# A change to a kernel

A Trainium2 kernel in raw Bass for eight cores. Each change is traced through the code before it is run; then its result is given, and at the end why.

## The inputs

From the reference program:

~~~python
kernel_name = 'mk_adj_seq_d4_adj_r2_3fea8d'
~~~

The reference program's inputs, by name, type and shape, before any split over the cores:

~~~text
x: float32 [8, 1024, 256]
adj: int32 [8, 1024, 1024]
L0_gnn_ln1_g: float32 [256]
L0_gnn_ln1_b: float32 [256]
L0_gnn_ln2_g: float32 [256]
L0_gnn_ln2_b: float32 [256]
L0_gnn_wq: float32 [256, 256]
L0_gnn_bq: float32 [256]
L0_gnn_wk: float32 [256, 256]
L0_gnn_bk: float32 [256]
L0_gnn_wv: float32 [256, 256]
L0_gnn_bv: float32 [256]
L0_gnn_wo: float32 [256, 256]
L0_gnn_bo: float32 [256]
L0_gnn_w1: float32 [256, 1024]
L0_gnn_b1: float32 [1024]
L0_gnn_w2: float32 [1024, 256]
L0_gnn_b2: float32 [256]
L1_gnn_W: float32 [512, 256]
L1_gnn_b: float32 [256]
L1_gnn_gamma: float32 [256]
L1_gnn_beta: float32 [256]
L2_gnn_Wq: float32 [256, 256]
L2_gnn_Wk: float32 [256, 256]
L2_gnn_Wv: float32 [256, 256]
L2_gnn_Wo: float32 [256, 256]
L2_gnn_bo: float32 [256]
L2_gnn_gamma: float32 [256]
L2_gnn_beta: float32 [256]
L3_gnn_Wq: float32 [2, 128, 256]
L3_gnn_bq: float32 [2, 128]
L3_gnn_Wk: float32 [2, 128, 256]
L3_gnn_bk: float32 [2, 128]
L3_gnn_Wc: float32 [2, 256, 256]
L3_gnn_ln_g: float32 [2, 256]
L3_gnn_ln_b: float32 [2, 256]
~~~

## The kernel

This version passes the check below. Parts that the changes do not touch are left out, as marked.

~~~python
import concourse.bass as bass
from concourse import mybir
from contextlib import ExitStack
F32 = mybir.dt.float32
F32R = mybir.dt.float32r
I32 = mybir.dt.int32
ALU = mybir.AluOpType
ACT = mybir.ActivationFunctionType
P = 128
D = 256
DC = D // P
BIG = 1.0e30
EPS = 1.0e-5
TURNED_BEFORE = 6
DV = D + 2
class Preload:
    def __init__(self, nc, ctx, N, w1, w2, w_fold, w_dir, gamma, beta, b1, b2):
        self.mask = ctx.enter_context(nc.sbuf_tensor("mask", [P, N // P, N], F32))
# ... lines 19 to 24 left out
        self.col = ctx.enter_context(nc.sbuf_tensor("mlp_col", [P, 2, DC], F32))
# ... lines 26 to 43 left out
class FirstNorm:
    def __init__(self, nc, ctx, x, z, tiles):
        def sb(name, shape):
            return ctx.enter_context(nc.sbuf_tensor(f"first_{name}", shape, F32))
        self.x, self.z, self.tiles = x, z, tiles
        self.stats, self.mean_var, self.c = sb("stats", [P, tiles, 6]), sb("mean_var", [P, tiles, 2]), sb("c", [P, 4, tiles])
        self.stats_part, self.stats_done, self.c_part, self.c_done, self.z_done = (
            nc.alloc_semaphore(name=f"first_{n}") for n in ("stats_part", "stats_done", "c_part", "c_done", "z_done"))
    def statistics(self, dve, t):
        dve.bn_stats(self.stats[:, t, :], self.x[:, t, :]).then_inc(self.stats_part, 1)
    def aggregate(self, dve):
        dve.wait_ge(self.stats_part, self.tiles)
        for t in range(self.tiles):
            dve.bn_aggr(self.mean_var[:, t, :], self.stats[:, t, :]).then_inc(self.stats_done, 1)
    def constants(self, pool, small):
        half, minus, eps = (small[:, k:k + 1].to_broadcast([P, self.tiles]) for k in range(3))
        pool.wait_ge(self.stats_done, self.tiles)
        pool.tensor_tensor(self.c[:, 0, :], self.mean_var[:, :, 1], eps, ALU.add).then_inc(self.c_part, 1)
        pool.wait_ge(self.c_part, 1)
        pool.tensor_tensor(self.c[:, 1, :], self.c[:, 0, :], half, ALU.pow).then_inc(self.c_part, 1)
        pool.wait_ge(self.c_part, 2)
        pool.tensor_tensor(self.c[:, 3, :], self.mean_var[:, :, 0], self.c[:, 1, :], ALU.mult).then_inc(self.c_part, 1)
        pool.wait_ge(self.c_part, 3)
        pool.tensor_tensor(self.c[:, 2, :], self.c[:, 3, :], minus, ALU.mult).then_inc(self.c_done, 1)
# ... lines 68 to 71 left out
class AttentionWeights:
    def __init__(self, nc, ctx, tag, wq, wk, wv, wo, bq, bk, bo, gamma, beta, score_scale, preload=None):
        def sb(name, shape, dt=F32):
            return ctx.enter_context(nc.sbuf_tensor(f"{tag}_{name}", shape, dt))
        self.folded = wo is not None
        self.sources, self.bq, self.bk, self.bo, self.gamma, self.beta = [wq, wk, wv] + [wo] * self.folded, bq, bk, bo, gamma, beta
        self.score_scale = score_scale
        self.preload = preload
        self.raw = preload.w_fold if preload else [sb(f"w_raw{i}", [P, DC, w.shape[1]]) for i, w in enumerate(self.sources)]
        QW = D if self.folded else P
        self.wq, self.wv = ([sb(f"{n}_{part}", [P, DC, w], F32R) for part in ("hi", "lo")] for n, w in (("wq", QW), ("wv", D)))
# ... lines 83 to 87 left out
            self.wk = [sb(f"wk_{part}", [P, DC, P], F32R) for part in ("hi", "lo")]
# ... lines 89 to 103 left out
    def fold(self, pe, j, m, banks):
# ... lines 105 to 109 left out
    def vector(self, dve, piece, banks=None):
        if piece == 0:
            dve.wait_ge(self.w_in, 16 * self.loads)
            if self.folded:
                for j in range(2):
                    dve.wait_ge(self.w_ps, j + 1)
                    dve.tensor_scalar(self.w_fold[j][:], banks[j][:].rearrange("p (c n) -> p c n", c=DC),
                                      self.score_scale if j == 0 else 1.0, None, ALU.mult).then_inc(self.w_part, 1)
            else:
                dve.tensor_scalar(self.raw[0][:], self.raw[0][:], self.score_scale, None, ALU.mult).then_inc(self.w_part, 1)
                dve.tensor_scalar(self.bqk[:, 0:1], self.bqk[:, 0:1], self.score_scale, None, ALU.mult).then_inc(self.w_part, 1)
        else:
            pairs = ([(self.w_fold[0], self.wq), (self.w_fold[1], self.wv)] if self.folded else
                     [(self.raw[0], self.wq), (self.raw[1], self.wk), (self.raw[2], self.wv)])
            full, (hi, lo) = pairs[piece - 1]
            dve.wait_ge(self.w_part, 2 * piece)
            dve.tensor_copy(hi[:], full[:]).then_inc(self.w_part, 1)
            dve.wait_ge(self.w_part, 2 * piece + 1)
            dve.tensor_tensor(lo[:], full[:], hi[:].bitcast(F32), ALU.subtract).then_inc(self.w_part, 1)
def attention_layers(nc, consts, direction, x_in, x_other, out, stored, mask, xT, qT, v, weights, N):
    T = N // P
    HALF = 512
    L = len(weights)
    RING = 3
    QC = [DC if w.folded else 1 for w in weights]
    order = []
    for w, qc in zip(weights, QC):
        q0, q1 = ([("Q", h, m) for m in range(qc)] for h in range(2))
        k0, k1 = ([("K", h, 0)] * (not w.folded) for h in range(2))
        order.append([("X", 0), ("X", 1), ("X", 2)] + q0 + k0 + [("V", 0), ("V", 1), ("X", 3), ("V", 2)] + k1 + q1 + [("V", 3)])
    order[0] = [("V", 1), ("X", 3), ("V", 2), ("Q", 1, 0), ("Q", 1, 1), ("V", 3)]
    base = [sum(len(o) for o in order[:l]) for l in range(L + 1)]
# ... lines 142 to 146 left out
    with nc.cleanup_on_exit(), ExitStack() as ctx:
        def sb(name, shape, dt=F32):
            return ctx.enter_context(nc.sbuf_tensor(f"att_{name}", shape, dt))
        def pb(name, shape):
            return ctx.enter_context(nc.psum_tensor(f"att_{name}", shape, F32))
        def sem(name):
            return nc.alloc_semaphore(name=f"att_{name}")
        ident, small = consts
        xT_hi, xT_lo = xT
# ... lines 156 to 167 stand in the diff
        ln_c = [sb(f"ln_c{j}", [P, 4]) for j in range(2)]
        ps_s = [pb("ps_s1", [P, N])]
        ps_p = pb("ps_p", [P, HALF])
        ps_o = pb("ps_o", [P, HALF])
        ps_s.insert(0, pb("ps_s0", [P, N]))
        ps_t = pb("ps_t", [P, N])
# ... lines 174 to 184 stand in the diff
        G = L * T
        @block.sync
        def _(sp):
            direction.sync(sp)
            sp.wait_ge(direction.new_done, T)
            for w in weights[1:]:
                w.sync(sp)
            out_t = out[0].rearrange("(t p) d -> t p d", p=P)
            for t in range(T):
                if t < T - 1:
                    sp.wait_ge(new_done, normed_by(G - T + t))
                else:
                    sp.wait_ge(last_done, L)
                sp.dma_start(out_t[t], xs[L % 2][:, t, :]).then_inc(stored, 16)
# ... lines 199 to 210 stand in the diff
                if g >= 2:
                    pool.wait_ge(normed, normed_by(g - 2))
                    if g % T == 1:
                        pool.wait_ge(last_done, g // T)
                pool.tensor_tensor(c[:, 0:1], mv[:, 1:2], small[:, 2:3], ALU.add).then_inc(rstd_part, 1)
                pool.wait_ge(rstd_part, 3 * g + 1)
                pool.tensor_tensor(c[:, 1:2], c[:, 0:1], small[:, 0:1], ALU.pow).then_inc(rstd_part, 1)
                pool.wait_ge(rstd_part, 3 * g + 2)
                pool.tensor_tensor(c[:, 3:4], mv[:, 0:1], c[:, 1:2], ALU.mult).then_inc(rstd_part, 1)
                pool.wait_ge(rstd_part, 3 * g + 3)
                pool.tensor_tensor(c[:, 2:3], c[:, 3:4], small[:, 1:2], ALU.mult).then_inc(rstd_done, 1)
            def affine(g):
                l, t = divmod(g, T)
                w, new = weights[l], xs[(l + 1) % 2][:, t, :]
                pool.wait_ge(normed, normed_by(g))
                pool.tensor_tensor(new, new, w.gamma_row[:], ALU.mult).then_inc(new_part, 1)
                pool.wait_ge(new_part, normed_by(g))
                pool.tensor_tensor(new, new, w.beta_row[:], ALU.add).then_inc(new_done, 1)
            direction.gpsimd(pool)
            for l, w in enumerate(weights):
                if w.folded:
# ... lines 232 to 241 stand in the diff
        @block.scalar
        def _(act):
            def high(l, i):
                kind, n, w = order[l][i], base[l] + i, weights[l]
                act.wait_ge(proj_full, n + 1)
                ps = bank(l, i)
                j, bias = kind[1], 0.0
                s = slice(j * HALF, (j + 1) * HALF)
                if kind[0] == "X":
                    dst, src = xT_hi[:, :, 2 * j * P:(2 * j + 2) * P], ps.rearrange("p (c n) -> p c n", c=DC)
                elif kind[0] == "Q":
                    dst, src, bias = qT_hi[:, kind[2], s], ps, 0.0 if w.folded else w.bqk[:, 0:1]
                elif kind[0] == "K":
                    dst, src, bias = kT[l][0][:, 0, s], ps, w.bqk[:, 1:2]
                else:
# ... lines 257 to 273 stand in the diff
                act.activation(xs[(l + 1) % 2][:, t, :], y[g % 2][:], ACT.Identity, bias=ln_c[g % 2][:, 2:3],
                               scale=ln_c[g % 2][:, 1:2]).then_inc(normed, 1)
            direction.scalar(act)
            for l in range(L):
# ... lines 278 to 287 stand in the diff
                        high(l + 1, g - end + EARLY)
        @block.tensor
        def _(pe):
            def three(out, l_hi, l_lo, r_hi, r_lo, n, last):
                pe.matmul(out, l_hi, r_hi, start=(n == 0), stop=False)
                pe.matmul(out, l_hi, r_lo, start=False, stop=False)
                return pe.matmul(out, l_lo, r_hi, start=False, stop=(n == last))
            def fill(l, i):
                kind, n, w, j = order[l][i], base[l] + i, weights[l], order[l][i][1]
                ps = bank(l, i)
                if n >= RING:
                    pe.wait_ge(proj_lo, n - RING + 1)
# ... lines 300 to 306 stand in the diff
                        pe.wait_ge(new_done, normed_by((l - 1) * T + 2 * j + 1))
                        if j == T // 2 - 1:
                            pe.wait_ge(last_done, l)
                    else:
                        pe.wait_ge(direction.new_done, T)
                    for c in range(DC):
                        for r in range(2):
                            mm = pe.transpose(ps[:, (2 * c + r) * P:(2 * c + r + 1) * P],
                                              xs[l % 2][:, 2 * j + r, c * P:(c + 1) * P], ident[:])
                elif kind[0] == "V":
                    if 2 * j >= TURNED_BEFORE or l > 0:
                        pe.wait_ge(proj_lo, place(l, ("X", j)))
                    for r in range(2):
                        ts = slice((2 * j + r) * P, (2 * j + r + 1) * P)
                        for c in range(DC):
                            mm = three(ps[:, r * D:(r + 1) * D], xT_hi[:, c, ts], xT_lo[:, c, ts], w.wv[0][:, c, :],
                                       w.wv[1][:, c, :], c, DC - 1)
                else:
                    if not w.folded:
                        pe.wait_ge(w.w_part, w.steps)
                    if 4 * j + 2 >= TURNED_BEFORE or l > 0:
                        pe.wait_ge(proj_lo, place(l, ("X", 2 * j + 1)))
                    matrix = w.wq if kind[0] == "Q" else w.wk
                    ws = slice(kind[2] * P, (kind[2] + 1) * P)
                    for c in range(DC):
                        mm = three(ps, matrix[0][:, c, ws], matrix[1][:, c, ws], xT_hi[:, c, s], xT_lo[:, c, s], c, DC - 1)
                mm.then_inc(proj_full, 1)
            def scores(g):
                l, t = divmod(g, T)
                if t == 0:
                    pe.wait_ge(proj_lo, max(place(l, kind) for kind in (("X",), ("K",), ("Q", 0))))
                if g >= 2:
                    pe.wait_ge(bias_used, g - 1)
                q = slice(t * P, (t + 1) * P)
                for h in range(2):
                    ks = slice(h * HALF, (h + 1) * HALF)
                    for c in range(QC[l]):
                        mm = three(ps_s[g % 2][:, ks], qT_hi[:, c, q], qT_lo[:, c, q], kT[l][0][:, c, ks], kT[l][1][:, c, ks],
                                   c, QC[l] - 1)
                mm.then_inc(score_full, 1)
# ... lines 347 to 371 stand in the diff
            for l in range(L):
                first, end = l * T, (l + 1) * T
                for i in range(EARLY if l else 0, len(order[l]) - 1):
                    fill(l, i)
                scores(first)
                fill(l, len(order[l]) - 1)
                scores(first + 1)
                turn(first)
                for g in range(first, end):
                    if g + 2 < end:
                        scores(g + 2)
                    if g + 1 < end:
                        turn(g + 1)
                    if g >= end - EARLY and l + 1 < L:
                        fill(l + 1, g - end + EARLY)
                    weigh(g)
# ... lines 388 to 396 stand in the diff
                dve.wait_ge(proj_hi, n + 1)
                ps = bank(l, i)
                j, bias = kind[1], None
                s = slice(j * HALF, (j + 1) * HALF)
                if kind[0] == "X":
                    s = slice(2 * j * P, (2 * j + 2) * P)
                    dst, src, hi = xT_lo[:, :, s], ps.rearrange("p (c n) -> p c n", c=DC), xT_hi[:, :, s]
                elif kind[0] == "Q":
                    dst, src, hi = qT_lo[:, kind[2], s], ps, qT_hi[:, kind[2], s]
                    bias = None if w.folded else w.bqk[:, 0:1]
                elif kind[0] == "K":
                    dst, src, hi, bias = kT[l][1][:, 0, s], ps, kT[l][0][:, 0, s], w.bqk[:, 1:2]
                else:
                    s = slice(2 * j, 2 * j + 2)
                    dst, src, hi = v_lo[:, s, 0:D], ps.rearrange("p (t n) -> p t n", n=D), v_hi[:, s, 0:D]
                if bias is None:
                    dve.tensor_tensor(dst, src, hi.bitcast(F32), ALU.subtract).then_inc(proj_lo, 1)
                else:
                    dve.scalar_tensor_tensor(dst, src, bias, hi.bitcast(F32), ALU.add, ALU.subtract).then_inc(proj_lo, 1)
# ... lines 416 to 455 stand in the diff
                w, row, new = weights[l], y[g % 2], xs[(l + 1) % 2][:, T - 1, :]
                dve.wait_ge(stats_done, g + 1)
                dve.scalar_tensor_tensor(row[:], row[:], mean_var[g % 2][:, 0:1], w.gamma_row[:], ALU.subtract, ALU.mult)\
                   .then_inc(last_part, 1)
                if l + 1 < L:
                    low(l + 1, EARLY)
                dve.wait_ge(last_part, l + 1)
                dve.wait_ge(rstd_part, 3 * g + 2)
                dve.scalar_tensor_tensor(new, row[:], ln_c[g % 2][:, 1:2], w.beta_row[:], ALU.mult, ALU.add).then_inc(last_done, 1)
            for l in range(L):
                first, end = l * T, (l + 1) * T
                for i in range(EARLY + 1 if l else 0, len(order[l]) - 1):
                    low(l, i)
                shift(first)
                low(l, len(order[l]) - 1)
                shift(first + 1)
                p_low(first)
                for g in range(first, end):
                    if g + 2 < end:
# ... lines 475 to 485 stand in the diff
                    if g == end - 2 and l + 1 < L:
                        low(l + 1, 0)
                    if l == 0 and g < weights[1].pieces:
                        for w in weights[1:]:
                            w.vector(dve, g)
# ... lines 491 to 497 stand in the diff
class Direction:
    def __init__(self, sync, gpsimd, scalar, tensor, vector, out_full, out_read, proj_lo, new_done, tiles):
        self.sync, self.gpsimd, self.scalar, self.tensor, self.vector = sync, gpsimd, scalar, tensor, vector
        self.out_full, self.out_read, self.proj_lo, self.new_done, self.tiles = out_full, out_read, proj_lo, new_done, tiles
def direction_layer(nc, tag, consts, started, nextT, nextQ, nextV, following, x_tok, x_new, adj, mask, adjT, w_parts, bias, gamma, beta, N):
    T = N // P
    XB, YB = T // 2, T
    NP = XB + YB
    RING = 4
    HALF = 512
    NEXT = TURNED_BEFORE // 2
    with ExitStack() as ctx:
        def sb(name, shape, dt=F32):
            return ctx.enter_context(nc.sbuf_tensor(f"{tag}_{name}", shape, dt))
        def pb(name, shape):
            return ctx.enter_context(nc.psum_tensor(f"{tag}_{name}", shape, F32))
# ... lines 514 to 517 left out
        ident, small = consts
        kind_const = sb("kind_const", [P, 2])
        xT_hi, xT_lo = nextQ
        y_hi, y_lo = sb("y_hi", [P, T, 2, DV], F32R), sb("y_lo", [P, T, 2, DV], F32R)
        off = [sb(f"off{j}", [P, T, P]) for j in range(2)]
        adj_sb = [sb(f"adj_sb{j}", [P, T, P], I32) for j in range(2)]
        kind1 = [sb(f"kind1_{j}", [P, T, P], F32R) for j in range(2)]
        kind2 = [sb(f"kind2_{j}", [P, T, P], F32R) for j in range(2)]
        cnt, inv = sb("cnt", [P, 2, 1]), sb("inv", [P, 2, 1])
        mean1, mean12, y = sb("mean1", [P, D]), sb("mean12", [P, D]), sb("y", [P, D])
        stats, mean_var, ln_c = sb("stats", [P, 6]), sb("mean_var", [P, 2]), sb("ln_c", [P, 4])
        ps_o = [pb("ps_o1", [P, 2, HALF])]
        ring = [pb(f"ring{i}", [P, HALF]) for i in range(RING)]
        ps_o.insert(0, pb("ps_o0", [P, 2, HALF]))
        mlp = started.mlp
        names = ("rows_in kind_const_made ones_made proj_full proj_hi proj_lo kind1_made kind2_part kind2_made out_full out_read "
                 "fin_part stats_done rstd_part rstd_done normed new_part new_done mask_made")
        (rows_in, kind_const_made, ones_made, proj_full, proj_hi, proj_lo, kind1_made, kind2_part, kind2_made, out_full, out_read,
         fin_part, stats_done, rstd_part, rstd_done, normed, new_part, new_done, mask_made) = (sem(n) for n in names.split())
# ... lines 537 to 551 left out
        def sync(sp):
# ... lines 553 to 558 left out
            sp.wait_ge(mlp.out_full, T)
# ... lines 560 to 562 left out
            sp.dma_start(mask[:, EARLY_MASKS:T, :].bitcast(I32), adj_t[:, EARLY_MASKS:T, :]).then_inc(mask_in, 16)
# ... lines 564 to 567 left out
        def gpsimd(pool):
            started.gpsimd(pool)
            pool.wait_ge(rows_in, 16 * 3)
            for t in range(T):
                pool.wait_ge(stats_done, t + 1)
                pool.tensor_tensor(ln_c[:, 0:1], mean_var[:, 1:2], small[:, 2:3], ALU.add).then_inc(rstd_part, 1)
                pool.wait_ge(rstd_part, 3 * t + 1)
                pool.tensor_tensor(ln_c[:, 1:2], ln_c[:, 0:1], small[:, 0:1], ALU.pow).then_inc(rstd_part, 1)
                pool.wait_ge(rstd_part, 3 * t + 2)
                pool.tensor_tensor(ln_c[:, 3:4], mean_var[:, 0:1], ln_c[:, 1:2], ALU.mult).then_inc(rstd_part, 1)
                pool.wait_ge(rstd_part, 3 * t + 3)
                pool.tensor_tensor(ln_c[:, 2:3], ln_c[:, 3:4], small[:, 1:2], ALU.mult).then_inc(rstd_done, 1)
                if t < T - 1:
                    pool.wait_ge(normed, t + 1)
                    pool.tensor_tensor(x_new[:, t, :], x_new[:, t, :], gamma_row[:], ALU.mult).then_inc(new_part, 1)
                    pool.wait_ge(new_part, t + 1)
                    pool.tensor_tensor(x_new[:, t, :], x_new[:, t, :], beta_row[:], ALU.add).then_inc(new_done, 1)
        def scalar(act):
            def high(n):
                ps, hi, _ = parts_of(n)
                act.wait_ge(proj_full, n + 1)
                act.activation(hi, ps, ACT.Identity).then_inc(proj_hi, 1)
            def make_kind2(t):
# ... lines 591 to 596 left out
                if t >= 2:
                    act.wait_ge(out_full, t - 1)
                act.activation(kind2[j][:], off[j][:], ACT.Relu, bias=kind_const[:, 1:2], scale=-1.0).then_inc(kind2_made, 1)
            def normalise(t):
                act.wait_ge(rstd_done, t + 1)
                act.activation(x_new[:, t, :], y[:], ACT.Identity, bias=ln_c[:, 2:3], scale=ln_c[:, 1:2]).then_inc(normed, 1)
# ... lines 603 to 615 left out
        def tensor(pe):
            def three(out, l_hi, l_lo, r_hi, r_lo, n, last):
                pe.matmul(out, l_hi, r_hi, start=(n == 0), stop=False)
                pe.matmul(out, l_hi, r_lo, start=False, stop=False)
                return pe.matmul(out, l_lo, r_hi, start=False, stop=(n == last))
            def turn(n, src, i):
# ... lines 622 to 625 left out
                mm.then_inc(proj_full, 1)
            def turn_next(i):
                pe.wait_ge(proj_lo, NP + i - RING + 1)
                pe.wait_ge(new_done, 2 * i + 2)
                turn(NP + i, x_new, i)
            def project_next(n):
                kind, j = PROJECTED_BEFORE[n - NP - NEXT][0], PROJECTED_BEFORE[n - NP - NEXT][-1]
                pe.wait_ge(proj_lo, max(n - RING + 1, NP + 2))
# ... lines 634 to 644 left out
                mm.then_inc(proj_full, 1)
            def aggregate(t):
                j = t % 2
                pe.wait_ge(kind1_made, t + 1)
                if t >= 2:
                    pe.wait_ge(out_read, t - 1)
                for d, kind in ((0, kind1), (1, kind2)):
                    if d == 1:
                        pe.wait_ge(kind2_made, t + 1)
                    for k in range(T):
                        if t == 0 and d == 0:
                            if k == 0:
                                pe.wait_ge(ones_made, 3)
                            pe.wait_ge(proj_lo, XB + k + 1)
                        pe.matmul(ps_o[j][:, d, 0:DV], kind[j][:, k, :], y_hi[:, k, d, :], start=(k == 0), stop=False)
                        mm = pe.matmul(ps_o[j][:, d, 0:DV], kind[j][:, k, :], y_lo[:, k, d, :], start=False, stop=(k == T - 1))
                mm.then_inc(out_full, 1)
# ... lines 662 to 688 left out
        def vector(dve):
            def low(n):
                ps, hi, lo = parts_of(n)
# ... lines 692 to 759 left out
class HeadsBias:
    def __init__(self, nc, ctx, tag, adj, N):
        def sb(name, shape, dt=F32):
            return ctx.enter_context(nc.sbuf_tensor(f"{tag}_{name}", shape, dt))
        self.N = N
        self.adj_t = adj[0].rearrange("(t p) m -> t p m", p=P)
        self.edges = [sb(f"edges{j}", [P, N]) for j in range(2)]
        self.bias = [sb(f"bias{j}", [P, N]) for j in range(2)]
# ... lines 768 to 775 left out
    def make_edges(self, act, g, part):
# ... lines 777 to 779 left out
        half = slice(part * self.N // 2, (part + 1) * self.N // 2)
# ... lines 781 to 787 left out
    for j, part in enumerate(order):
# ... lines 789 to 794 left out
def heads_project(nc, tag, consts, x_in, x_tok, qT, kT, q_stack, k_stack, qk_in, v, bias, g1, b1, wq, bq, wk, bk, wv, bv, N):
    T = N // P
    HALF = 512
# ... lines 798 to 800 left out
    HT = T // 2
    XQ = 4
# ... lines 803 to 807 left out
    with ExitStack() as ctx:
        def sb(name, shape, dt=F32):
            return ctx.enter_context(nc.sbuf_tensor(f"{tag}_{name}", shape, dt))
# ... lines 811 to 814 left out
        w_hi, w_lo = ([sb(f"w_{part}{i}", [P, DC, D], F32R) for i in (1, 2)] for part in ("hi", "lo"))
# ... lines 816 to 822 left out
        ident, small = consts
# ... lines 824 to 841 left out
        def sync(sp):
            for j in range(XQ):
                part = slice(j * T // XQ, (j + 1) * T // XQ)
# ... lines 845 to 858 left out
        def gpsimd(pool):
# ... lines 860 to 865 left out
            for j in range(2):
                half = slice(j * HT, (j + 1) * HT)
# ... lines 868 to 885 left out
        def low_part(dve, tile):
# ... lines 887 to 889 left out
            hi, lo = (qT, kT)[kind == "K"]
# ... lines 891 to 894 left out
        def three(pe, out, l_hi, l_lo, r_hi, r_lo, n, last):
            pe.matmul(out, l_hi, r_hi, start=(n == 0), stop=False)
            pe.matmul(out, l_hi, r_lo, start=False, stop=False)
            return pe.matmul(out, l_lo, r_hi, start=False, stop=(n == last))
# ... lines 899 to 916 left out
        def scalar(act):
            for i, vector in enumerate((g1, b1, bq, bk)):
                act.dma_start(vec_rows[:, i, :], vector.rearrange("(c p) -> c p", p=P)).then_inc(vec_in, 16)
            def normalise(j):
                act.wait_ge(rstd_done, j + 1)
                for t in range(j * HT, j * HT + HT // 2):
                    act.activation(z[:, t, :], x_tok[:, t, :], ACT.Identity, bias=ln_c[:, 2, t:t + 1],
                                   scale=ln_c[:, 1, t:t + 1]).then_inc(z_done_a, 1)
# ... lines 925 to 1087 left out
class HeadsBuffers:
    def __init__(self, nc, ctx, tag, N):
        def sb(name, shape, dt=F32):
            return ctx.enter_context(nc.sbuf_tensor(f"{tag}_{name}", shape, dt))
        T, NG = N // P, H // GROUP
        self.wo = sb("wo_raw", [P, DC, D]), sb("wo_hi", [P, DC, D], F32R), sb("wo_lo", [P, DC, D], F32R)
        self.bo_row = sb("bo_row", [P, D])
        self.score = [sb(f"score{i}", [P, N]) for i in range(3)]
        self.row_min = [sb(f"row_min{i}", [P, 1]) for i in range(3)]
        self.prob = [sb(f"prob{i}", [P, N]) for i in range(2)]
# ... lines 1098 to 1100 left out
        self.inv, self.att = sb("inv", [P, H, 1]), sb("att", [P, H, HD])
# ... lines 1102 to 1105 left out
def heads_and_mlp(nc, tag, consts, x_res, x_new, qT, kT, q_stack, k_stack, qk_in, v, bias, buffers, preload, first_norm, wo, bo,
                  fold, w_dir_parts, adj, first, N):
    T = N // P
    HALF = 512
    NG = H // GROUP
    STEPS = T * H
    LAST = STEPS - 1
    with ExitStack() as ctx:
        def sem(name):
            return nc.alloc_semaphore(name=f"{tag}_{name}")
        ident = consts[0]
        (wo_raw, wo_hi, wo_lo), bo_row, score, row_min, prob = buffers.wo, buffers.bo_row, buffers.score, buffers.row_min, buffers.prob
        sums, probT, outT, inv, att, (attT_hi, attT_lo) = buffers.sums, buffers.probT, buffers.outT, buffers.inv, buffers.att, buffers.attT
        with ExitStack() as banks:
            def pb(name, shape):
                return banks.enter_context(nc.psum_tensor(f"{tag}_{name}", shape, F32))
            ps_t = [pb(f"ps_t{i}", [P, HALF]) for i in (1, 2)]
            ps_s = [pb(f"ps_s{j}", [P, N]) for j in range(2)]
            ps_t = [pb("ps_t0", [P, HALF])] + ps_t
            ps_o = pb("ps_o", [P, 2, NG, P])
# ... lines 1126 to 1170 left out
        def scalar(act):
            def exps(n):
                act.wait_ge(taken, n + 1)
                if n >= 2:
                    act.wait_ge(turned, 2 * (n - 1))
                g, h = divmod(n, H)
                act.activation(prob[n % 2][:], score[n % 3][:], ACT.Exp, bias=row_min[n % 3][:], scale=-1.0,
                               accum_out=sums[g % 3][:, h:h + 1]).then_inc(exp_done, 1)
# ... lines 1179 to 1213 left out
        def tensor(pe):
            def three(out, l_hi, l_lo, r_hi, r_lo, n, last):
                pe.matmul(out, l_hi, r_hi, start=(n == 0), stop=False)
                pe.matmul(out, l_hi, r_lo, start=False, stop=False)
                return pe.matmul(out, l_lo, r_hi, start=False, stop=(n == last))
# ... lines 1219 to 1379 left out
class FeedForward:
    def __init__(self, nc, ctx, tag, consts, x_tok, x_out, preload, following, w_dir_parts, first_norm, adj, N):
        def sb(name, shape, dt=F32):
            return ctx.enter_context(nc.sbuf_tensor(f"{tag}_{name}", shape, dt))
        def pb(name, shape):
            return ctx.enter_context(nc.psum_tensor(f"{tag}_{name}", shape, F32))
        def sem(name):
            return nc.alloc_semaphore(name=f"{tag}_{name}")
        self.HALF = HALF = 512
        self.CT = CT = HALF // P
        self.NC = N // HALF
        self.preload, self.following, self.w_dir_parts, self.first_norm = preload, following, w_dir_parts, first_norm
        self.ident, self.small = consts
# ... lines 1393 to 1403 left out
        self.ps_o = [pb(f"ps_o{i}", [P, HALF]) for i in range(2)]
# ... lines 1405 to 1413 left out
        self.z_done, self.res_done, self.out_full, self.x_done, self.mask_made, self.table_loaded = (
            sem(n) for n in "z_done res_done out_full x_done mask_made table_loaded".split())
# ... lines 1416 to 1421 left out
    def gpsimd(self, pool):
        CT, ln_c, mean_var = self.CT, self.ln_c, self.mean_var
        half, minus, eps = (self.small[:, k:k + 1].to_broadcast([P, CT]) for k in range(3))
# ... lines 1425 to 1446 left out
    def w2_high_part(self, act, k):
        part = self.w2_half[k]
        act.activation(self.w2[0][:, part, :], self.preload.w2[:, part, :], ACT.Identity).then_inc(self.w2_high, 1)
    def split_high(self, act, c):
        col = self.preload.col
        for d in range(DC):
            act.wait_ge(self.z_full, DC * c + d + 1)
            act.activation(self.zT_parts[0][:, d, :], self.ps_z[:, d, :], ACT.Identity, bias=col[:, 1, d:d + 1],
                           scale=col[:, 0, d:d + 1]).then_inc(self.zT_high, 1)
    def scalar(self, act):
# ... lines 1457 to 1459 left out
        for c in range(self.NC):
            for f in range(FT):
# ... lines 1462 to 1465 left out
                act.activation(h[f % 2][:], self.ps_h[f % 2][:], ACT.Gelu, bias=self.preload.b1_col[:, f:f + 1]).then_inc(self.h_gelu, 1)
# ... lines 1467 to 1471 left out
            if c + 1 < self.NC:
                act.wait_ge(self.rstd_done, c + 1)
                for t in range(CT):
                    act.activation(self.z[:, t, :], self.x_c[c + 1][:, t, :], ACT.Identity, bias=ln_c[:, 2, t:t + 1],
                                   scale=ln_c[:, 1, t:t + 1]).then_inc(self.z_done, 1)
# ... lines 1477 to 1487 left out
    def tensor(self, pe):
        CT, ps_h, ps_o = self.CT, self.ps_h, self.ps_o
        (w1_hi, w1_lo), (w2_hi, w2_lo), (zT_hi, zT_lo), (h_hi, h_lo) = self.w1, self.w2, self.zT_parts, self.h_parts
        def three(out, l_hi, l_lo, r_hi, r_lo, n, last):
            pe.matmul(out, l_hi, r_hi, start=(n == 0), stop=False)
            pe.matmul(out, l_hi, r_lo, start=False, stop=False)
            return pe.matmul(out, l_lo, r_hi, start=False, stop=(n == last))
# ... lines 1495 to 1506 left out
        def output(c, t, f):
# ... lines 1508 to 1514 left out
            if f == FT - 1:
                mm.then_inc(self.out_full, 1)
# ... lines 1517 to 1530 left out
    def w1_low_part(self, dve, k):
        part = self.w1_half[k]
# ... lines 1533 to 1535 left out
    def w2_low_part(self, dve, k):
        part = self.w2_half[k]
# ... lines 1538 to 1540 left out
    def split_low(self, dve, c, d):
# ... lines 1542 to 1546 left out
        dve.tensor_scalar(zT[:, d, :], self.ps_z[:, d, :], col[:, 0, d:d + 1], col[:, 1, d:d + 1], ALU.mult, ALU.add).then_inc(self.zT_made, 1)
        dve.wait_ge(self.zT_made, n + 1)
        dve.tensor_tensor(zT_lo[:, d, :], zT[:, d, :], zT_hi[:, d, :].bitcast(F32), ALU.subtract).then_inc(self.zT_low, 1)
    def vector(self, dve):
        CT, NC, h, (h_hi, h_lo) = self.CT, self.NC, self.h, self.h_parts
        stats, mean_var, w_dir_parts, preload = self.stats, self.mean_var, self.w_dir_parts, self.preload
        self.w1_low_part(dve, 1)
        for c in range(NC):
            last = c == NC - 1
            for f in range(FT):
# ... lines 1557 to 1563 left out
                dve.tensor_tensor(h_lo[:, f, :], h[f % 2][:], h_hi[:, f, :].bitcast(F32), ALU.subtract).then_inc(self.h_low, 1)
                if n in (1, 3):
                    self.w2_low_part(dve, n // 2)
            if not last:
# ... lines 1568 to 1570 left out
                for t in range(CT):
                    dve.bn_aggr(mean_var[:, t, :], stats[:, t, :]).then_inc(self.stats_done, 1)
            dve.wait_ge(self.res_done, c + 1)
            for t in range(CT):
# ... lines 1575 to 1577 left out
                dve.wait_ge(self.out_full, CT * c + t + 1)
                dve.tensor_tensor(self.x_new[c][:, t, :], self.ps_o[t % 2][:, 0:D], self.x_c[c][:, t, :], ALU.add).then_inc(self.x_done, 1)
# ... lines 1580 to 1585 left out
                if last and t == 0:
                    dve.tensor_copy(w_dir_parts[0][:], preload.w_dir).then_inc(self.w_part, 1)
                if last and t == 1:
                    dve.wait_ge(self.w_part, 1)
                    dve.tensor_tensor(w_dir_parts[1][:], preload.w_dir, w_dir_parts[0][:].bitcast(F32), ALU.subtract).then_inc(self.w_part, 1)
                if last and t == 1:
                    self.low_following(dve)
                if last and 2 * t < EARLY_MASKS:
                    dve.wait_ge(self.mask_in[t], 16)
                    for m in (2 * t, 2 * t + 1):
                        make_mask(dve, preload.mask, m).then_inc(self.mask_made, 1)
def graph_net(nc, x, adj, adj_turned, ln1_g, ln1_b, ln2_g, ln2_b, wq0, bq0, wk0, bk0, wv0, bv0, wo0, bo0, w1, b1, w2, b2,
              w_dir, b_dir, gamma1, beta1, wq2, wk2, wv2, wo2, bo2, gamma2, beta2, wq3, bq3, wk3, bk3, wc3, gamma3, beta3,
              out):
    B, N, _ = x.shape
    out_stored = nc.alloc_semaphore(name="out_stored")
    T = N // P
    L, _, F = wq3.shape
    with ExitStack() as tokens:
        x_a, x_b = (tokens.enter_context(nc.sbuf_tensor(f"x_{n}", [P, T, D], F32)) for n in "ab")
        consts = [tokens.enter_context(nc.sbuf_tensor(n, [P, w], F32)) for n, w in (("ident", P), ("small", 3))]
        preload = Preload(nc, tokens, N, w1, w2, (wq2, wk2, wv2, wo2), w_dir, ln2_g, ln2_b, b1, b2)
        with ExitStack() as heads:
            qT, kT = (preload.parts(i, N) for i in range(2))
            q_stack = heads.enter_context(nc.sbuf_tensor("q_stack", [PARTS * HD, H, N], F32R))
            k_stack = heads.enter_context(nc.sbuf_tensor("k_stack", [PARTS * HD, H, N], F32R))
            v = heads.enter_context(nc.sbuf_tensor("v_heads", [P, T, H, HD], F32))
            qk_in = [nc.alloc_semaphore(name=f"qk_in{c}") for c in range(DC + 1)]
            bias = HeadsBias(nc, heads, "bias", adj, N)
# ... lines 1615 to 1629 stand in the diff
            "L0_gnn_w1", "L0_gnn_b1", "L0_gnn_w2", "L0_gnn_b2", "L1_gnn_W", "L1_gnn_b", "L1_gnn_gamma", "L1_gnn_beta",
            "L2_gnn_Wq", "L2_gnn_Wk", "L2_gnn_Wv", "L2_gnn_Wo", "L2_gnn_bo", "L2_gnn_gamma", "L2_gnn_beta",
            "L3_gnn_Wq", "L3_gnn_bq", "L3_gnn_Wk", "L3_gnn_bk", "L3_gnn_Wc", "L3_gnn_ln_g", "L3_gnn_ln_b"]
def build_program(nc, shapes):
    args = []
    for name, (shape, dtype) in shapes.items():
        args.append(nc.dram_tensor(name, list(shape), dtype, kind="ExternalInput").ap())
    args.append(nc.dram_tensor("out", list(shapes["x"][0]), F32, kind="ExternalOutput").ap())
    graph_net(nc, *args)
def kernel(**inputs):
# ... lines 1640 to 1642 left out
    x, adj = np.asarray(inputs["x"]), np.asarray(inputs["adj"])
    B, N, _ = adj.shape
    adj_turned = adj.reshape(B, N // 128, 128, N // 128, 128).transpose(0, 1, 4, 3, 2)
# ... lines 1646 to 1651 left out
    cores = [{"x": np.ascontiguousarray(x[b:b + 1]), "adj": np.ascontiguousarray(adj[b:b + 1]),
              "adj_turned": np.ascontiguousarray(adj_turned[b:b + 1]), **shared} for b in range(B)]
# ... lines 1654 to 1657 left out
~~~

## The check

Each version is built for the chip and then run in the instruction-level simulator with its race detector on. The run must end, and the outputs must be finite and agree with the reference within bounds. A version can fail by a data race, a semaphore race, a deadlock, NaN or inf, wrong values, a read of memory that it has not written, or a refusal by the build. The simulator fills memory that was never written with NaN and refuses most reads of bytes that still belong to an earlier tile. The race detector takes semaphore waits and drains, with what follows from them, as order. Queue order serves between TensorE's matmuls and transposes, except in the row-tile case below; on another engine it does not order a compute instruction's write after an earlier compute instruction's read, whatever the distance. It also counts as data races, when nothing orders them, two engines on one PSUM bank and 32-partition quadrant, reads included; two matmuls from different row tiles of one tiling mode into one bank and quadrant; and two Pool instructions in which different Q7 cores both read or both write the same 16 partitions, the cores being counted from each operand's start partition. A wait on an engine's compute instruction covers its earlier compute instructions. Most reads of SBUF or PSUM bytes last written under another tensor's name are refused, padding included.

## Change 1, to the kernel above

~~~diff
--- before.py
+++ after.py
@@ -156,12 +156,12 @@
         qT_hi, qT_lo = qT
         k_own = [sb(f"kT_{part}", [P, 1, N], F32R) for part in ("hi", "lo")]
         kT = [(xT_hi, xT_lo) if w.folded else k_own for w in weights]
-        v_hi, v_lo = v
+        v_both, v_hi, v_lo = v
         score = [sb(f"score{j}", [P, N]) for j in range(2)]
-        prob = [sb(f"prob{j}", [P, T, P]) for j in range(2)]
+        prob = [sb(f"prob{j}", [P, N]) for j in range(2)]
         prob_hi, prob_lo = ([sb(f"prob_{part}{j}", [P, T, P], F32R) for j in range(2)] for part in ("hi", "lo"))
-        row_max = [sb(f"row_max{j}", [P, 1]) for j in range(2)]
-        has_key = [sb(f"has_key{j}", [P, 1]) for j in range(2)]
+        row_min = [sb(f"row_min{j}", [P, 1]) for j in range(2)]
+        row_sum, has_key = sb("row_sum", [P, L * T]), sb("has_key", [P, L * T])
         inv = sb("inv", [P, 2])
         y = [sb(f"y{j}", [P, D]) for j in range(2)]
         stats, mean_var = sb("stats", [P, 6]), [sb(f"mean_var{j}", [P, 2]) for j in range(2)]
@@ -174,11 +174,11 @@
         ring = [ps_p[:], ps_t[:, 0:HALF], ps_t[:, HALF:2 * HALF]]
         def bank(l, i):
             return ring[(base[l] + i + (l == 0)) % RING]
-        names = ("proj_full proj_hi proj_lo ones_made score_full bias_used shifted turned exp_done prob_high prob_low_1 "
-                 "prob_low_2 out_full out_read has_key_made inv_made stats_part stats_done rstd_part rstd_done normed new_part "
+        names = ("proj_full proj_hi proj_lo score_full bias_used turned exp_done prob_high prob_low "
+                 "out_full out_part out_read has_key_made inv_made stats_part stats_done rstd_part rstd_done normed new_part "
                  "new_done res_biased last_part last_done")
-        (proj_full, proj_hi, proj_lo, ones_made, score_full, bias_used, shifted, turned, exp_done, prob_high, prob_low_1,
-         prob_low_2, out_full, out_read, has_key_made, inv_made, stats_part, stats_done, rstd_part, rstd_done, normed, new_part,
+        (proj_full, proj_hi, proj_lo, score_full, bias_used, turned, exp_done, prob_high, prob_low,
+         out_full, out_part, out_read, has_key_made, inv_made, stats_part, stats_done, rstd_part, rstd_done, normed, new_part,
          new_done, res_biased, last_part, last_done) = (sem(n) for n in names.split())
         block = ctx.enter_context(nc.Block())
         xs = [x_in, x_other]
@@ -199,12 +199,6 @@
             sp.wait_ge(stored, 16 * T)
         @block.gpsimd
         def _(pool):
-            def p_low(g):
-                pool.wait_ge(prob_high, 2 * g + 2)
-                for k in (2, 3):
-                    part = slice(k * T // 4, (k + 1) * T // 4)
-                    pool.tensor_tensor(prob_lo[g % 2][:, part, :], prob[g % 2][:, part, :],
-                                       prob_hi[g % 2][:, part, :].bitcast(F32), ALU.subtract).then_inc(prob_low_2, 1)
             def norm_consts(g):
                 c, mv = ln_c[g % 2], mean_var[g % 2]
                 pool.wait_ge(stats_done, g + 1)
@@ -232,10 +226,7 @@
                     pool.wait_ge(proj_full, place(l, ("X",)))
                     pool.tensor_tensor(xs[l % 2][:], xs[l % 2][:], w.bo_row[:].unsqueeze(1).to_broadcast([P, T, D]), ALU.add)\
                         .then_inc(res_biased, 1)
-                p_low(l * T)
                 for g in range(l * T, (l + 1) * T):
-                    if g + 1 < (l + 1) * T:
-                        p_low(g + 1)
                     if g > l * T:
                         affine(g - 1)
                     norm_consts(g)
@@ -257,17 +248,19 @@
                     dst, src = v_hi[:, 2 * j:2 * j + 2, 0:D], ps.rearrange("p (t n) -> p t n", n=D)
                 act.activation(dst, src, ACT.Identity, bias=bias).then_inc(proj_hi, 1)
             def exps(g):
+                act.wait_ge(bias_used, g + 1)
+                if g >= 2:
+                    act.wait_ge(turned, 2 * (g - 1))
+                act.activation(prob[g % 2][:], score[g % 2][:], ACT.Exp, bias=row_min[g % 2][:], scale=-1.0,
+                               accum_out=row_sum[:, g:g + 1]).then_inc(exp_done, 1)
+            def p_high(g):
                 for h in range(2):
                     half = slice(h * T // 2, (h + 1) * T // 2)
                     act.wait_ge(turned, 2 * g + h + 1)
                     if g >= 2 and h == 0:
                         act.wait_ge(out_full, g - 1)
-                    act.activation(prob[g % 2][:, half, :], ps_t[:, h * HALF:(h + 1) * HALF].rearrange("p (t n) -> p t n", n=P),
-                                   ACT.Exp).then_inc(exp_done, 1)
-                for h in range(2):
-                    half = slice(h * T // 2, (h + 1) * T // 2)
-                    act.wait_ge(exp_done, 2 * g + h + 1)
-                    act.activation(prob_hi[g % 2][:, half, :], prob[g % 2][:, half, :], ACT.Copy).then_inc(prob_high, 1)
+                    act.activation(prob_hi[g % 2][:, half, :], ps_t[:, h * HALF:(h + 1) * HALF].rearrange("p (t n) -> p t n", n=P),
+                                   ACT.Copy).then_inc(prob_high, 1)
             def normalise(g):
                 l, t = divmod(g, T)
                 act.wait_ge(rstd_done, g + 1)
@@ -278,10 +271,14 @@
                 for i in range(EARLY if l else 0, len(order[l])):
                     high(l, i)
                 exps(l * T)
+                p_high(l * T)
+                exps(l * T + 1)
                 end = (l + 1) * T
                 for g in range(l * T, end):
                     if g + 1 < end:
-                        exps(g + 1)
+                        p_high(g + 1)
+                    if g + 2 < end:
+                        exps(g + 2)
                     if g > l * T:
                         normalise(g - 1)
                     if g >= end - EARLY and l + 1 < L:
@@ -300,7 +297,7 @@
                 elif n == RING - 1:
                     pe.wait_ge(direction.proj_lo, direction.tiles)
                 if l > 0 and 0 < i < RING:
-                    pe.wait_ge(exp_done, 2 * l * T)
+                    pe.wait_ge(prob_low, 2 * l * T)
                 s = slice(j * HALF, (j + 1) * HALF)
                 if kind[0] == "X":
                     if l > 0:
@@ -347,25 +344,24 @@
             def turn(g):
                 if g % T == 0:
                     pe.wait_ge(proj_lo, base[g // T + 1])
-                pe.wait_ge(shifted, g + 1)
+                pe.wait_ge(exp_done, g + 1)
                 for h in range(2):
                     if g > 0:
-                        pe.wait_ge(exp_done, 2 * (g - 1) + h + 1)
+                        pe.wait_ge(prob_low, 2 * (g - 1) + h + 1)
                     for k in range(h * T // 2, (h + 1) * T // 2):
-                        mm = pe.transpose(ps_t[:, k * P:(k + 1) * P], score[g % 2][:, k * P:(k + 1) * P], ident[:])
+                        mm = pe.transpose(ps_t[:, k * P:(k + 1) * P], prob[g % 2][:, k * P:(k + 1) * P], ident[:])
                     mm.then_inc(turned, 1)
             def weigh(g):
-                if g == 0:
-                    pe.wait_ge(ones_made, 3)
-                else:
+                if g > 0:
                     pe.wait_ge(out_read, g)
                 for k in range(T):
-                    if k == 0:
-                        pe.wait_ge(prob_low_1, g + 1)
-                    elif k == T // 2 or k == 3 * T // 4:
-                        pe.wait_ge(prob_low_2, 2 * g + 4 * k // T - 1)
-                    mm = three(ps_o[:, 0:DV], prob_hi[g % 2][:, k, :], prob_lo[g % 2][:, k, :], v_hi[:, k, :], v_lo[:, k, :],
-                               k, T - 1)
+                    if k % (T // 2) == 0:
+                        pe.wait_ge(prob_high, 2 * g + 2 * k // T + 1)
+                    pe.matmul(ps_o[:], prob_hi[g % 2][:, k, :], v_both[:, k, :], start=(k == 0), stop=False)
+                for k in range(T):
+                    if k % (T // 2) == 0:
+                        pe.wait_ge(prob_low, 2 * g + 2 * k // T + 1)
+                    mm = pe.matmul(ps_o[:, 0:D], prob_lo[g % 2][:, k, :], v_hi[:, k, :], start=False, stop=(k == T - 1))
                 mm.then_inc(out_full, 1)
             direction.tensor(pe)
             pe.wait_ge(direction.out_read, T - 1)
@@ -388,9 +384,6 @@
         @block.vector
         def _(dve):
             direction.vector(dve)
-            dve.memset(v_hi[:, :, D:D + 1].bitcast(F32), 1.0).then_inc(ones_made, 1)
-            dve.memset(v_hi[:, :, D + 1:DV].bitcast(F32), 0.0).then_inc(ones_made, 1)
-            dve.memset(v_lo[:, :, D:DV].bitcast(F32), 0.0).then_inc(ones_made, 1)
             inverses = 0
             def low(l, i):
                 kind, n, w = order[l][i], base[l] + i, weights[l]
@@ -416,40 +409,46 @@
             def shift(g):
                 dve.wait_ge(score_full, g + 1)
                 if g >= 2:
-                    dve.wait_ge(turned, 2 * (g - 1))
-                dve.tensor_tensor_reduce(score[g % 2][:], ps_s[g % 2][:], mask[:, g % T, :], 1.0, -3.0e38, ALU.add, ALU.max,
-                                         row_max[g % 2][:]).then_inc(bias_used, 1)
-                dve.wait_ge(bias_used, g + 1)
-                dve.tensor_scalar(score[g % 2][:], score[g % 2][:], row_max[g % 2][:], None, ALU.subtract).then_inc(shifted, 1)
-                dve.tensor_scalar(has_key[g % 2][:], row_max[g % 2][:], -0.1 * BIG, None, ALU.is_gt).then_inc(has_key_made, 1)
+                    dve.wait_ge(exp_done, g - 1)
+                dve.tensor_tensor_reduce(score[g % 2][:], ps_s[g % 2][:], mask[:, g % T, :], 1.0, 3.0e38, ALU.add, ALU.min,
+                                         row_min[g % 2][:]).then_inc(bias_used, 1)
+                if not weights[g // T].folded:
+                    dve.wait_ge(bias_used, g + 1)
+                    dve.tensor_scalar(has_key[:, g:g + 1], row_min[g % 2][:], 0.1 * BIG, None, ALU.is_lt).then_inc(has_key_made, 1)
             def p_low(g):
-                half = slice(0, T // 2)
-                dve.wait_ge(prob_high, 2 * g + 1)
-                dve.tensor_tensor(prob_lo[g % 2][:, half, :], prob[g % 2][:, half, :], prob_hi[g % 2][:, half, :].bitcast(F32),
-                                  ALU.subtract).then_inc(prob_low_1, 1)
+                for h in range(2):
+                    half = slice(h * T // 2, (h + 1) * T // 2)
+                    dve.wait_ge(prob_high, 2 * g + h + 1)
+                    dve.tensor_tensor(prob_lo[g % 2][:, half, :], ps_t[:, h * HALF:(h + 1) * HALF].rearrange("p (t n) -> p t n", n=P),
+                                      prob_hi[g % 2][:, half, :].bitcast(F32), ALU.subtract).then_inc(prob_low, 1)
             def finish(g):
                 nonlocal inverses
                 l, t = divmod(g, T)
-                dve.wait_ge(out_full, g + 1)
-                dve.reciprocal(inv[:, 0:1], ps_o[:, D:D + 1]).then_inc(inv_made, 1)
+                dve.wait_ge(exp_done, g + 1)
+                dve.reciprocal(inv[:, 0:1], row_sum[:, g:g + 1]).then_inc(inv_made, 1)
                 inverses += 1
                 dve.wait_ge(inv_made, inverses)
                 iv = inv[:, 0:1]
                 if weights[l].folded:
                     dve.wait_ge(res_biased, 1)
                 else:
-                    dve.wait_ge(has_key_made, g + 1)
+                    dve.wait_ge(has_key_made, g - T + 1)
                     iv = inv[:, 1:2]
-                    dve.tensor_tensor(iv, inv[:, 0:1], has_key[g % 2][:], ALU.mult).then_inc(inv_made, 1)
+                    dve.tensor_tensor(iv, inv[:, 0:1], has_key[:, g:g + 1], ALU.mult).then_inc(inv_made, 1)
                     inverses += 1
                     dve.wait_ge(inv_made, inverses)
                 if g >= 2:
                     dve.wait_ge(normed, normed_by(g - 2))
-                dve.scalar_tensor_tensor(y[g % 2][:], ps_o[:, 0:D], iv, xs[l % 2][:, t, :], ALU.mult, ALU.add).then_inc(out_read, 1)
+                dve.wait_ge(out_full, g + 1)
+                dve.scalar_tensor_tensor(y[g % 2][:], ps_o[:, D:2 * D], iv, xs[l % 2][:, t, :], ALU.mult, ALU.add).then_inc(out_part, 1)
+                dve.wait_ge(out_part, g + 1)
+                dve.scalar_tensor_tensor(y[g % 2][:], ps_o[:, 0:D], iv, y[g % 2][:], ALU.mult, ALU.add).then_inc(out_read, 1)
             def statistics(g):
                 dve.wait_ge(out_read, g + 1)
                 dve.bn_stats(stats[:], y[g % 2][:]).then_inc(stats_part, 1)
                 dve.wait_ge(stats_part, g + 1)
+                if g % T == 1 and g > T:
+                    dve.wait_ge(rstd_done, g - 1)
                 dve.bn_aggr(mean_var[g % 2][:], stats[:]).then_inc(stats_done, 1)
             def norm_last(l):
                 g = (l + 1) * T - 1
@@ -475,11 +474,9 @@
                         shift(g + 2)
                     if g == end - 1 and l + 1 < L:
                         low(l + 1, 1)
-                    if g == end - 2:
+                    if g + 1 < end:
                         p_low(g + 1)
                     finish(g)
-                    if g < end - 2:
-                        p_low(g + 1)
                     statistics(g)
                     if g == end - 1:
                         norm_last(l)
@@ -491,7 +488,7 @@
 TINY = 1.0e-13
 EARLY_MASKS = 6
 def make_mask(dve, mask, t):
-    return dve.tensor_scalar(mask[:, t, :], mask[:, t, :].bitcast(I32), 0.0, -BIG, ALU.is_equal, ALU.mult)
+    return dve.tensor_scalar(mask[:, t, :], mask[:, t, :].bitcast(I32), 0.0, BIG, ALU.is_equal, ALU.mult)
 KINDS_AT = (7, 9)
 MASKS_AT = (8, 10)
 PROJECTED_BEFORE = [("Q", 0, 0), ("Q", 0, 1), ("V", 0)]
@@ -1615,15 +1612,16 @@
             first_norm = FirstNorm(nc, heads, x_b, x_a, T // 2)
             first = heads_project(nc, "proj", consts, x, x_a, qT, kT, q_stack, k_stack, qk_in, v, bias, ln1_g, ln1_b, wq0, bq0, wk0, bk0, wv0, bv0, N)
             buffers = HeadsBuffers(nc, heads, "heads", N)
-        fold = AttentionWeights(nc, tokens, "fold_w", wq2, wk2, wv2, wo2, None, None, bo2, gamma2, beta2, float(D) ** -0.5, preload)
+        fold = AttentionWeights(nc, tokens, "fold_w", wq2, wk2, wv2, wo2, None, None, bo2, gamma2, beta2, -float(D) ** -0.5, preload)
         w_dir_parts = [tokens.enter_context(nc.sbuf_tensor(f"w_dir_{part}", [P, 2, DC, D], F32R)) for part in ("hi", "lo")]
         started = heads_and_mlp(nc, "heads", consts, x_a, x_b, qT, kT, q_stack, k_stack, qk_in, v, bias, buffers, preload, first_norm, wo0, bo0,
                       fold, w_dir_parts, adj, first, N)
         qT, xT = ([tokens.enter_context(nc.sbuf_tensor(f"{n}T_{part}", [P, DC, N], F32R)) for part in ("hi", "lo")] for n in "qx")
-        v = [tokens.enter_context(nc.sbuf_tensor(f"v_{part}", [P, T, DV], F32R)) for part in ("hi", "lo")]
-        direction = direction_layer(nc, "dir", consts, started, xT, qT, v, fold, x_a, x_b, adj, preload.mask, adj_turned, w_dir_parts, b_dir, gamma1, beta1, N)
+        v_both = tokens.enter_context(nc.sbuf_tensor("v_both", [P, T, 2 * D], F32R))
+        v = [v_both, v_both[:, :, 0:D], v_both[:, :, D:2 * D]]
+        direction = direction_layer(nc, "dir", consts, started, xT, qT, v[1:], fold, x_a, x_b, adj, preload.mask, adj_turned, w_dir_parts, b_dir, gamma1, beta1, N)
         last = [AttentionWeights(nc, tokens, f"att{k}_w", wq3[k], wk3[k], wc3[k], None, bq3[k], bk3[k], None, gamma3[k],
-                                 beta3[k], float(F) ** -0.5) for k in range(L)]
+                                 beta3[k], -float(F) ** -0.5) for k in range(L)]
         attention_layers(nc, consts, direction, x_b, x_a, out, out_stored, preload.mask, xT, qT, v, [fold] + last, N)
 _WEIGHTS = ["L0_gnn_ln1_g", "L0_gnn_ln1_b", "L0_gnn_ln2_g", "L0_gnn_ln2_b",
             "L0_gnn_wq", "L0_gnn_bq", "L0_gnn_wk", "L0_gnn_bk", "L0_gnn_wv", "L0_gnn_bv", "L0_gnn_wo", "L0_gnn_bo",
~~~

### Trace

**Step 1. The hunks in order.**
- Buffers: `v` becomes `v_both` plus two views. `prob` becomes `[P, N]`, `row_min[2]` replaces `row_max`, and `row_sum` and `has_key` get `L*T` columns.
- Semaphores: `ones_made`, `shifted`, `prob_low_1` and `prob_low_2` go; `prob_low` and `out_part` come.
- Pool: `p_low` goes.
- ACT: `exps` runs on `score` before the turn, with `accum_out`; `p_high` copies from `ps_t`.
- PE: `fill` and `turn` wait on `prob_low`; `turn` reads `prob`; `weigh` uses 512 columns.
- DVE: the ones memsets go; `shift`, `p_low`, `finish` and `statistics` change.
- Mask sign becomes `BIG`; `score_scale` is negated; `v[1:]` goes to the direction layer.

`ps_t[:, HALF:2 * HALF]` over `[P, N]` gives N = 1024 and T = 8.

**Step 2. Does the sign change hold everywhere?** The scale multiplies the folded bank 0, or `raw[0]` and `bqk[:, 0:1]`, so Q and its bias are both negated. Score is −s, plus 1e30 where masked. `ALU.min` gives −max(s), and `scale=-1.0` with bias `row_min` gives exp(s − max). In a fully masked row every score rounds to 1e30, so exp(0) = 1 and the sum is 1024; nothing is infinite. `has_key` uses `row_min < 0.1 * BIG`, the mirror of the old test, and layer 0 ignored `has_key` in effect before too. Other readers of `preload.mask` may stand in left-out direction lines; none is printed.

**Step 3. score, row_min and prob slots.** `shift(g)` writes slot g%2 after `exp_done >= g-1`. `exps` increments once per g, so the count g−1 means exps(g−2) ended; for g = 2 it is 1, for g = 9 it is 8. `exps(g)` rewrites `prob[g%2]` after `turned >= 2(g-1)`, which is the second half of turn(g−2).

Does the DVE read of `row_min` by `has_key` race with shift(g+2)? Queue order would not suffice. For an unfolded layer, shift(g+1) executes `dve.wait_ge(bias_used, g + 1)` at its own index, a wait on a DVE instruction later than has_key(g), and it covers that read. For the last pair of a layer, the `inv_made` waits in `finish` lie between.

**Step 4. ps_t, both banks.** For half h, PE writes and raises `turned` to 2g+h+1. ACT reads it and raises `prob_high` to the same number. DVE waits for that number and only then reads the same bank; ACT is by then at most on the other bank. PE's turn(g+1) waits `prob_low >= 2g+h+1`, which carries the ACT read with it. So no two engines meet in one bank, which the Trainium skill counts as a collision even for two reads.

At a layer edge, base is 0, 6, 18. Entry i = 0 of a later layer lands in `ps_p`, and i = 1, 2 in the halves of `ps_t`. These wait `prob_low >= 2*l*T`: 16 for l = 1, after all eight p_low pairs. turn(8) waits `proj_lo` at `base[2]`, so every projection has been read out.

**Step 5. prob_hi and prob_lo slots.** `p_high(g)` waits `out_full >= g-1`, so weigh(g−2) is over, and with it the p_low(g−2) that weigh(g−2) awaited. `p_low(g)` waits `prob_high`, so it inherits the same order. In `weigh`, k = 0 waits 2g+1 and k = 4 waits 2g+8//8+1 = 2g+2; both loops use those counts.

**Step 6. The 512-column accumulation.** `ps_o` is `[P, 512]` fp32, exactly one bank. The k = 0 matmul has `start=True` over all columns; k = 1..7 add. Columns 0:256 collect hi·hi and 256:512 collect hi·lo. The `prob_lo` matmuls use `start=False` on 0:D, where the written bits are set, so they add. No second start clears the bank. Columns D:2D never get their own `stop`; by the Trainium skill's PSUM page the last flag has no observable effect, and the bank's final matmul does carry it. The product set equals that of `three`.

**Step 7. finish.** It reads `row_sum[:, g:g+1]` after `exp_done >= g+1`. The accumulator output follows the heads' existing form into reused columns without a clear, so it overwrites. `has_key_made` now counts only unfolded layers: g = 8 needs 1, g = 23 needs 16, matching `g - T + 1`. Each `scalar_tensor_tensor` takes one PSUM tensor; the second reads `y` after `out_part >= g+1`, incremented by the first. `out_read` comes from the second, so PE's `out_read >= g` covers both reads. `inv` is rewritten after the `out_read` wait in `statistics`, which covers its readers.

**Step 8. What did Pool's removed p_low order?** PE's waits on its `prob_low_2` tied PE, and thus DVE, to Pool's progress. The place at risk is `mean_var[g%2]`, read by norm_consts(g−2). Normally `normed_by(g-2)` in `finish` implies rstd_done g−1. For g = 9, tile 7 is normalised on DVE and gives no `normed`; the new `dve.wait_ge(rstd_done, g - 1)` waits for 8, which is norm_consts(7)'s last write. g = 17 is alike; g = 1 has no predecessor. `ln_c` keeps its `normed` and `last_done` waits.

**Step 9. Does any cycle arise?** Start of a layer: PE issues scores(f), last fill, scores(f+1), turn(f). DVE runs shift(f), last low, shift(f+1), p_low(f). ACT runs highs, exps(f), p_high(f), exps(f+1). exps(f) needs shift(f) only; turn(f) needs exps(f) and the last low; p_high(f) needs turn(f). All advance.

Middle, g = 3: PE scores(5), turn(4), weigh(3). scores(5) needs shift(3). DVE shift(5) needs exps(3). turn(4) needs exps(4) and p_low(3), both earlier. ACT p_high(4) needs weigh(2), queued before turn(4). DVE p_low(4), then finish(3) with weigh(3), whose inputs exist.

Last trips: at g = 7 PE's fill(1, 1) needs `prob_low` 16, raised by p_low(7) in DVE's trip 6. DVE's low(1, 1) and ACT's high(1, 1) follow. The new `rstd_done` wait hangs on Pool, which needs stats already issued.

**Step 10. Removed ones and v_both.** `y_hi` in the direction layer keeps its own DV columns. V tiles 1 to 3 come from `order[0]`; the inherited V tile 0 is projected in the direction layer through `nextV`. All 512 columns are thus written under `v_both`. weigh(0) stands behind turn(0)'s `proj_lo` wait at `base[1]`, and `direction.proj_lo` is awaited by a fill. F32R outputs are written as F32R by ACT and DVE, as before.

**Step 11. Space and aliasing.** The `v` pair falls from 16512 to 16384 bytes per partition; two 24-column tensors add little if L = 2. The direction layer's own tensors, allocated after it, therefore shift by 128 bytes. Attention buffers have first writes after scores(0), behind `direction.new_done` T. Whether earlier direction loads touch heads' bytes differently rests on left-out lines.

**Step 12. Weighing.** Nothing printed leads to a failure. The riskiest new access is DVE's `p_low` reading `ps_t` beside ACT and PE, closed by `dve.wait_ge(prob_high, 2 * g + h + 1)` and `pe.wait_ge(prob_low, 2 * (g - 1) + h + 1)`. Next is `mean_var` at g = 9, closed by the `rstd_done` wait. The forecast is that this version passes, with residual risk in the unseen layout.

Verdict before the run: it passes the check (chance of passing: 86 in 100).

### Result

The version passed the check. It also gave the right result on a Trainium2 chip.

## Why change 1 passed

A near version failed with a data race:

~~~text
RaceCondition: Single-core race (core 0)
WRITE(att_mean_var1) without proper synchronization with prior op READ(att_mean_var1) which is Pool instruction #131, but this WRITE is only synchronized with Pool instructions through #130.
Prior Instruction I-449 :  PL TensorTensor wait:S[att_rstd_part]>=23 out=[dt.float32@att_ln_c1_set+3:[[4, 128], [1, 1]]] in=[dt.float32@att_mean_var1_set:[[2, 128], [1, 1]], dt.float32@att_ln_c1_set+1:[[4, 128], [1, 1]]] op=AluOpType.mult  update:S[att_rstd_part]++1
[cut]
~~~

From that version to this one:

~~~diff
--- before.py
+++ after.py
@@ -448,4 +448,6 @@
                 dve.bn_stats(stats[:], y[g % 2][:]).then_inc(stats_part, 1)
                 dve.wait_ge(stats_part, g + 1)
+                if g % T == 1 and g > T:
+                    dve.wait_ge(rstd_done, g - 1)
                 dve.bn_aggr(mean_var[g % 2][:], stats[:]).then_inc(stats_done, 1)
             def norm_last(l):
~~~

The weakest point is `mean_var[g % 2]` at the second tile of a later layer, where DVE rewrites a slot that Pool last read for the previous layer's final tile. That tile, g = 7, is normalised by `norm_last`, which waits only `rstd_part, 3 * g + 2`, or 23. This covers Pool's `ALU.pow` but not the multiply after it, which reads `mv[:, 0:1]`.

The near version's message shows that gap. The prior read waits `S[att_rstd_part]>=23` and is Pool instruction #131, while the write is ordered only through #130, so the reader is `norm_consts(7)`'s third instruction. The message does not print the writer; it is likely `bn_aggr` at g = 9.

The two added lines make g = 9 wait for `rstd_done` 8. The last instruction of `norm_consts(7)` raises it, and a wait on a Pool instruction covers earlier ones, by the check's stated rule.

In the older kernel Pool issued `p_low(9)` after `norm_consts(7)`, `weigh(9)` waited for `prob_low_2`, and `finish(9)` for `out_full`. The removal of Pool's `p_low` cut that chain. Other tiles appear to be covered by `normed_by(g - 2)`, whose definition is left out. The wait for g = 17 follows the same arithmetic if a third layer exists.

The trace in hindsight. The forecast was right, and step 8 decided it: it named `mean_var`, g = 9 and the value 8. It did not spell out that `norm_last` stops one Pool instruction short, nor the exact old chain through `prob_low_2`.

Step 9 has one false phrase: "exps(f) needs shift(f) only". From f = 8 the code also waits `turned, 2 * (g - 1)`, which is 14, and every layer's `exps(f)` is queued behind its last `high`. The conclusion stands, since turn(6) is earlier.

Step 12 ranked `ps_t` above `mean_var`; the near run broke at `mean_var`. Steps 2, 8 and 11 rested partly on left-out lines: mask readers, `normed_by`, and layout. The pass settles those doubts for this program and check.

To carry over. When work is removed from one engine, list the cross-engine waits on its instructions and check which older reads on that engine they also ordered, especially at layer edges, where a final tile takes another path and may wait on a semaphore count one instruction too early.
